# A change to a kernel

A Trainium2 kernel in raw Bass. Each change is traced through the code before it is run; then its result is given, and at the end why.

## The inputs

From the reference program:

~~~python
kernel_name = 'mk_flamingo_gated_d1_seqx_r4_667d55'
~~~

The reference program's inputs, by name, type and shape:

~~~text
x: float32 [8, 112, 256]
ctx_1024: float32 [8, 375, 256]
g_xattn: float32 [1]
g_ffn: float32 [1]
L0_xattn_Wq: float32 [256, 256]
L0_xattn_bq: float32 [256]
L0_xattn_Wk: float32 [256, 256]
L0_xattn_bk: float32 [256]
L0_xattn_Wv: float32 [256, 256]
L0_xattn_bv: float32 [256]
L0_xattn_Wo: float32 [256, 256]
L0_xattn_bo: float32 [256]
L0_ffn_gate_w: float32 [256, 8]
L0_ffn_gate_b: float32 [8]
L0_ffn_sw1: float32 [1, 256, 512]
L0_ffn_sb1: float32 [1, 512]
L0_ffn_sw2: float32 [1, 256, 256]
L0_ffn_sb2: float32 [1, 256]
L0_ffn_rw1: float32 [8, 256, 512]
L0_ffn_rb1: float32 [8, 512]
L0_ffn_rw2: float32 [8, 256, 256]
L0_ffn_rb2: float32 [8, 256]
~~~

## The kernel

This version passes the check below. Parts that the changes do not touch are left out, as marked.

~~~python
from contextlib import ExitStack
import concourse.bass as bass
from concourse import mybir
BF16 = mybir.dt.bfloat16
I32 = mybir.dt.int32
U32 = mybir.dt.uint32
F32 = mybir.dt.float32
F32R = mybir.dt.float32r
ALU = mybir.AluOpType
ACT = mybir.ActivationFunctionType
AX = mybir.AxisListType
B, S, D = 8, 112, 256
HEADS, HD = 16, 16
KC = D // 128
TOK = B * S
HALF = TOK // 2
G = 4
NG = HEADS // G
E = 9
ER = 8
F = 256
PIECES = 3
PW = 512
EPS = 1e-5
NEG = -1e30
LEAST = -3e38
PART = 128
TOP = 2
NT = TOP * TOK // PART + ER - 1
POOL_SUMS = (0, 3, 6)
XG = 4
NV = 4
def block_kernel(nc, x, ctxT, wqT, wkT, wvT, woT, bqk, bvo, gates, gate_w, gate_b, w_all, b_routed,
                 b1_shared, b2_shared, out):
    with ExitStack() as ctx:
        def sb(name, shape, dt=F32, scope=ctx):
            return scope.enter_context(nc.sbuf_tensor(name, shape, dt))
        def sem(name):
            return ctx.enter_context(nc.semaphore(name))
# ... lines 40 to 49 left out
        att = ctx.enter_context(ExitStack())
        qT = sb("qT", [128, KC, TOK], scope=att)
        kT = sb("kT", [128, KC, TOK], scope=att)
        wv_sb = sb("wv_sb", [128, KC, D], scope=att)
        wo_sb = sb("wo_sb", [128, KC, D], scope=att)
# ... lines 55 to 70 left out
        wk_sb = sb("wk_sb", [128, KC, D], scope=early)
        ctxT_sb = sb("ctxT_sb", [128, KC, TOK], scope=early)
        xhatT = sb("xhatT", [128, KC, HALF], scope=early)
        early.close()
        pT_sb = sb("pT_sb", [S, 2, G, S], scope=att)
# ... lines 76 to 95 left out
        both = sb("both", [S, 2 * B, ER], BF16)
        rank = sb("rank", [S, B, ER])
        before = sb("before", [S, S], BF16)
# ... lines 99 to 146 left out
        route = ctx.enter_context(ExitStack())
        x2T_hi = sb("x2T_hi", [128, KC, TOK], F32R, scope=route)
        x2T = sb("x2T", [128, KC, TOK], scope=route)
        x2T_lo = sb("x2T_lo", [128, KC, TOK], F32R, scope=route)
        g_sh = x2T
        gs_hi = sb("gs_hi", [128, KC, TOK], F32R, scope=route)
        gs_lo = sb("gs_lo", [128, KC, TOK], F32R, scope=route)
        abu = sb("abu", [128, 3 * HALF], scope=route)
        a_sh = [abu[:, 0:HALF], x2n_all[:, 0:HALF]]
        b_sh = [abu[:, HALF:2 * HALF], x2n_all[:, HALF:2 * HALF]]
        u_sh = [abu[:, 2 * HALF:3 * HALF], x2n_all[:, 2 * HALF:3 * HALF]]
        slot_hot = sb("slot_hot", [S, TOP * B, PART], F32R, scope=route)
        tile_val = sb("tile_val", [S, TOP * B, NV, NT], F32R, scope=route)
# ... lines 160 to 162 left out
        x_rows = nc.dram_tensor("x_rows", [TOK, D], F32, kind="Internal").ap()
        y_rows = nc.dram_tensor("y_rows", [TOP * TOK + NT * PART, D], F32, kind="Internal").ap()
        bank = [ctx.enter_context(nc.psum_tensor(f"bank{n}", [128, 512], F32)) for n in range(8)]
        def grid(t, p, n, w):
            return t[0:p, 0:n * w].rearrange("p (n w) -> p n w", n=n)
# ... lines 168 to 206 left out
        s_fc = sem("expert_consts_ready")
        s_x2hi, s_x2t32 = sem("x2T_hi_ready"), sem("x2T_ready")
        s_xr, s_hot, s_pos, s_cnt = sem("x_rows_stored"), sem("hot_ready"), sem("pos_ready"), sem("counts_ready")
        s_te, s_eh = sem("tile_experts_ready"), sem("e_hot_ready")
# ... lines 211 to 223 left out
        s_chain = sem("router_step")
        s_x2t, s_x2lo = sem("x2n_transposed"), sem("x2T_lo_ready")
        s_lg = sem("logits_ready")
        s_gexp = sem("gate_exp_ready")
# ... lines 228 to 233 left out
        def head_rows(h):
            return slice(HD * (h % 8), HD * (h % 8) + HD)
        @block.sync
        def _(sp):
            def load_x(n):
                half = slice(n * B // 2, (n + 1) * B // 2)
                sp.dma_start(x_sb[:, half, :], x[:, half, :]).then_inc(s_x[n], 16)
            def load_ctx(n):
                half = slice(n * HALF, (n + 1) * HALF)
                sp.dma_start(ctxT_sb[:, :, half], ctxT[:, :, half]).then_inc(s_ctx[n], 16)
            load_ctx(0)
# ... lines 245 to 254 left out
            def load_keys(p, h):
                g = h // G
                sp.dma_start(k_diag[head_rows(h), g::2, h % G, bass.ds(p % 2 * 2, 2), :],
                             kT[head_rows(h), :, bass.ds(p * (2 * S), 2 * S)]).then_inc(s_kd[g], 16)
            def load_weights(e, j):
                sp.wait_ge(s_wlo, PIECES * (e - 1) + j + 1)
                sp.dma_start(raw[:, j, :], w_all[bass.ds(PIECES * e + j, 1)].rearrange("a p n -> (a p) n"))\
                    .then_inc(s_raw[j], 16)
            def load_ahead(p, first=False, more=True):
                for b in range(2):
                    for g in range(NG):
                        if g:
                            load_weights(2 * p + 1 + b, g - 1)
                        if more and b == 0:
                            for h in (2 * g, 2 * g + 1):
                                if h % G == 0:
                                    if not first:
                                        sp.wait_ge(s_sc, NG * (2 * p - 1) + h // G + 3)
                                    sp.wait_ge(s_kd[h // G], 16 * G * (p + 1))
                                load_keys(p + 1, h)
# ... lines 275 to 294 left out
                sp.dma_start(x_rows.rearrange("(b s) d -> s b d", s=S)[:, half, :], x2n[:, half, :])\
                    .then_inc(s_xr, 16)
            sp.wait_ge(s_brow, 2)
            sp.wait_ge(s_fc, 1)
            sp.dma_start(bias[0:ER, :].bitcast(F32), b_hi[:, :].bitcast(F32)).then_inc(s_bias, 16)
            sp.dma_start(bias[ER:2 * ER, :].bitcast(F32), b_lo[:, :].bitcast(F32)).then_inc(s_bias, 16)
            for n in range(2):
                sp.wait_ge(s_yw[n], 16 * ((NT + 1 - n) // 2))
            for b in range(B):
                sp.dma_start(y_back[:, :, b, :],
                             y_rows[0:TOP * TOK, :].rearrange("(k b s) d -> s k b d", k=TOP, s=S)[:, :, b, :])\
                    .then_inc(s_yback[b], 16)
            for b in range(B):
                sp.wait_ge(s_fin[b], 1)
                sp.dma_start(out[b], acc[:, b, :]).then_inc(s_out, 16)
            sp.wait_ge(s_out, 16 * B)
        @block.gpsimd
        def _(pool):
            nc.gpsimd.memset(ident[:, :], 0.0).then_inc(s_const, 1)
            nc.gpsimd.memset(mask[:, :], 0.0).then_inc(s_const, 1)
            pool.wait_ge(s_const, 2)
            nc.gpsimd.affine_select(out=ident[:, :], in_=ident[:, :], compare_op=ALU.not_equal, fill=1.0,
                                    base=0, pattern=[[-1, 128]], channel_multiplier=1).then_inc(s_const, 1)
            nc.gpsimd.affine_select(out=mask[:, :], in_=mask[:, :], compare_op=ALU.is_ge, fill=NEG,
                                    base=0, pattern=[[-1, S]], channel_multiplier=1).then_inc(s_const, 1)
            nc.gpsimd.memset(k_diag[:, :, :, :, :], 0.0).then_inc(s_zero, 1)
            nc.gpsimd.memset(v_pad[:, :, :, :, :], 0.0).then_inc(s_const, 1)
            def split(e, j):
                    at = bass.ds(PW * (PIECES * e + j), PW)
                    pool.wait_ge(s_whi, PIECES * e + j + 1)
                    nc.gpsimd.tensor_tensor(w_lo[:, at], raw[:, j, :], w_hi[:, at], ALU.subtract)\
                        .then_inc(s_wlo, 1)
            def shift(b, g):
                pool.wait_ge(s_mk, NG * b + g + 1)
                nc.gpsimd.tensor_tensor(sc_sb[:, g % 2, :, :], sc_sb[:, g % 2, :, :],
                                        rowmax[:, g % 2, :].unsqueeze(2).to_broadcast([S, G, S]), ALU.subtract)\
                    .then_inc(s_sh, 1)
            with pool.Fori(0, B, 2) as b:
                for n in range(2):
                    for g in range(NG):
                        shift(b + n, g)
                        if g:
                            split(b + n, g - 1)
            for j in range(PIECES):
                split(E - 1, j)
            pool.wait_ge(s_wlo, PIECES * E)
            pool.wait_ge(s_x2, B)
            nc.gpsimd.memset(bias[:, :].bitcast(F32), 0.0).then_inc(s_fc, 1)
            small = dict(allow_small_or_imprecise_dtypes=True)
            nc.gpsimd.iota(rank[:, :, :], pattern=[[0, B], [1, ER]], base=-ER, channel_multiplier=0, **small)
            nc.gpsimd.iota(iota_j[:, :, :], pattern=[[0, ER], [PART, 7]], base=0, channel_multiplier=0, **small)
            nc.gpsimd.iota(iota_t[:, :, :], pattern=[[1, NT], [0, ER]], base=0, channel_multiplier=0, **small)
            nc.gpsimd.iota(iota_tok[:, :], pattern=[[1, NT]], base=0, channel_multiplier=0, **small)
            nc.gpsimd.iota(iota_p[:, :], pattern=[[1, PART]], base=0, channel_multiplier=0, **small)
            nc.gpsimd.iota(row8[:, :], pattern=[[0, 1]], base=0, channel_multiplier=1, **small).then_inc(s_fc, 1)
            nc.gpsimd.iota(dump[:, :], pattern=[[-PART, NT]], base=-TOP * TOK, channel_multiplier=-1, **small)
            nc.gpsimd.iota(vals[:, :, 1], pattern=[[S, TOP * B]], base=0, channel_multiplier=1, **small)
            nc.gpsimd.memset(vals[:, :, 0], 1.0)
            nc.gpsimd.memset(ones_b[:, :], 1.0)
            nc.gpsimd.memset(both[:, 0:B, :], 0.0)
            nc.gpsimd.memset(before[:, :], 1.0)
            nc.gpsimd.memset(less[:, :, :], 1.0).then_inc(s_fc, 1)
            pool.wait_ge(s_fc, 3)
            nc.gpsimd.affine_select(out=before[:, :], in_=before[:, :], compare_op=ALU.is_gt, fill=0.0,
                                    base=0, pattern=[[1, S]], channel_multiplier=-1)
            nc.gpsimd.affine_select(out=less[:, :, :], in_=less[:, :, :], compare_op=ALU.is_gt, fill=0.0,
                                    base=0, pattern=[[1, ER], [-1, ER]], channel_multiplier=0).then_inc(s_fc, 1)
            for n in range(2):
                for k in range(KC):
                    at = slice(n * HALF, (n + 1) * HALF)
                    pool.wait_ge(s_x2t32, 2 * n + k + 1)
                    pool.wait_ge(s_x2hi, 2 * n + k + 1)
                    nc.gpsimd.tensor_tensor(x2T_lo[:, k, at], x2T[:, k, at], x2T_hi[:, k, at], ALU.subtract)\
                        .then_inc(s_x2lo, 1)
            for n in range(2):
                for m in range(KC):
                    t = 2 * n + m
                    a, b, u, at = a_sh[t % 2], b_sh[t % 2], u_sh[t % 2], slice(n * HALF, (n + 1) * HALF)
                    pool.wait_ge(s_aa, t + 1)
                    nc.gpsimd.tensor_tensor(u, u, a, ALU.mult).then_inc(s_pu, 1)
                    pool.wait_ge(s_bb, t + 1)
                    pool.wait_ge(s_pu, t + 1)
                    nc.gpsimd.tensor_tensor(g_sh[:, m, at], u, b, ALU.mult).then_inc(s_gs, 1)
            def gather(t):
                if t >= XG:
                    pool.wait_ge(s_xtp, t - XG + 1)
                nc.gpsimd.indirect_dma_start(
                    xg[:, t % XG, :], None, x_rows, bass.IndirectOffsetOnAxis(ap=tok_i[:, t:t + 1], axis=0),
                    bounds_check=TOK - 1).then_inc(s_xg[t % XG], 16)
            def scatter(t):
                pool.wait_ge(s_yo, t + 1)
                nc.gpsimd.indirect_dma_start(
                    y_rows, bass.IndirectOffsetOnAxis(ap=row_i[:, t:t + 1], axis=0), ye[:, t % 2, :], None,
                    bounds_check=TOP * TOK + NT * PART - 1).then_inc(s_yw[t % 2], 16)
            pool.wait_ge(s_idx, 1)
            pool.wait_ge(s_xr, 32)
            pool.wait_ge(s_us, 8)
            for t in range(NT + XG + 1):
                if t < NT:
                    gather(t)
                if t > XG:
                    scatter(t - XG - 1)
            pool.wait_ge(s_xs, B)
            for n, b in enumerate(POOL_SUMS):
                pool.wait_ge(s_yback[b], 16)
                nc.gpsimd.tensor_tensor(acc[:, b, :], y_back[:, 0, b, :], y_back[:, 1, b, :], ALU.add)\
                    .then_inc(s_psum, 1)
                pool.wait_ge(s_psum, n + 1)
                nc.gpsimd.tensor_tensor(acc[:, b, :], acc[:, b, :], x_sb[:, b, :], ALU.add).then_inc(s_fin[b], 1)
        @block.tensor
        def _(pe):
            def keep_clock(n, ps=bank[7]):
                for _ in range(n):
                    nc.tensor.matmul(ps[:, 0:256], ident[:, :], ident[:, :].unsqueeze(1).to_broadcast([128, 2, 128]),
                                     start=True, stop=True)
            def project(ps, w, rhs, m, n):
                for k in range(KC):
                    last = nc.tensor.matmul(ps[:, 0:HALF], w[:, k, m * 128:(m + 1) * 128],
                                            rhs[:, k, n * HALF:(n + 1) * HALF], start=(k == 0), stop=(k == KC - 1))
                return last
            def keys(n):
                pe.wait_ge(s_ctx[n], 16)
                if n:
                    pe.wait_ge(s_xts, KC)
                for m in range(KC):
                    project(bank[2 * n + m], wk_sb, ctxT_sb, m, n).then_inc(s_k, 1)
            def turn_xhat(n):
                for b in range(4 * n, 4 * n + 4):
                    pe.wait_ge(s_xh, b + 1)
                    for k in range(KC):
                        mm = nc.tensor.transpose(bank[2 * n + 2 + k][:, (b % 4) * S:(b % 4 + 1) * S],
                                                 xhat[:, b, k * 128:(k + 1) * 128], ident[0:S, 0:S])
                mm.then_inc(s_xt, 1)
            def queries(n):
                pe.wait_ge(s_xts, KC * (n + 1))
                for m in range(KC):
                    if n:
                        pe.wait_ge(s_kt, KC + m + 1)
                    project(bank[4 - 2 * n + m], wq_sb, xhatT, m, 0).then_inc(s_q, 1)
            def values(p):
                if p >= 2:
                    pe.wait_ge(s_vs, p - 1)
                for b in (2 * p, 2 * p + 1):
                    for k in range(KC):
                        mm = nc.tensor.matmul(bank[6 + p % 2][0:S, (b % 2) * D:(b % 2 + 1) * D],
                                              ctxT_sb[:, k, b * S:(b + 1) * S], wv_sb[:, k, :],
                                              start=(k == 0), stop=(k == KC - 1))
                mm.then_inc(s_v, 1)
            pe.wait_ge(s_const, 3)
            keep_clock(4)
            pe.wait_ge(s_wk, 16)
            keys(0)
# ... lines 447 to 452 left out
            def scores(b, g, first):
                if g % 2 == 0:
                    pe.wait_ge(s_qn[g // 2], b + 1)
                pe.wait_ge(s_kd[g % 2], 16 * G * (b // 2 + 1))
                if not (first and g < 2):
                    pe.wait_ge(s_mk, NG * b + g - 1)
                nc.tensor.matmul(sc_ps[g % 2], q_now[:, g // 2, :],
                                 k_diag[:, g, :, bass.ds(b % 4, 1), :].rearrange("p h o s -> p h (o s)"),
                                 start=True, stop=True).then_inc(s_sc, 1)
            def turn(b, g, first):
                pe.wait_ge(s_ex, NG * b + g + 1)
                if not (first and g < 2):
                    pe.wait_ge(s_pts, NG * b + g - 1)
                for h in range(G):
                    mm = nc.tensor.transpose(pT_ps[g % 2][:, h, :], probs[:, g, h, :], ident[0:S, 0:S])
                mm.then_inc(s_pt, 1)
# ... lines 469 to 481 left out
            def turn_rsum(b, first):
                pe.wait_ge(s_re, b + 1)
                if not first:
                    pe.wait_ge(s_rts, b)
                for k in range(KC):
                    mm = nc.tensor.transpose(rT_ps[:, k, :],
                                             rexp[:, 8 * k:8 * k + 8, :].rearrange("p a d -> p (a d)"),
                                             ident[0:S, 0:S])
                mm.then_inc(s_rt, 1)
            def out_proj(b, first):
                pe.wait_ge(s_on, b + 1)
                if first:
                    pe.wait_ge(s_wo, 16)
                    pe.wait_ge(s_vs, B // 2)
                else:
                    pe.wait_ge(s_yb, b)
                for k in range(KC):
                    mm = nc.tensor.matmul(y_ps, oT_sb[:, k, :], wo_sb[:, k, :], start=(k == 0), stop=(k == KC - 1))
                mm.then_inc(s_y, 1)
            def attend(i, now=True, more=True, last=True, second=False, third=False):
                for g in range(NG):
                    if now and g:
                        scores(i, g, False)
                    if not now and g == 1:
                        keep_clock(4)
                    if last and g == 1:
                        out_proj(i - 2, third)
                    turn(i - 1, g, second)
                    if g:
                        pv(i - 1, g - 1, second)
                turn_rsum(i - 1, second)
                if more:
                    scores(i + 1, 0, False)
                pv(i - 1, NG - 1, second)
            pe.wait_ge(s_kt, KC)
            scores(0, 0, True)
            keys(1)
            pe.wait_ge(s_qt, KC)
            turn_xhat(1)
            scores(0, 1, True)
            scores(0, 2, True)
            queries(1)
            scores(0, 3, True)
            values(2)
            values(3)
            pe.wait_ge(s_qt, 2 * KC)
            scores(1, 0, False)
            attend(1, last=False, second=True)
            attend(2, third=True)
            with pe.Fori(3, B - 1) as i:
                attend(i)
            attend(B - 1, more=False)
            attend(B, now=False, more=False)
            keep_clock(2)
            out_proj(B - 1, False)
            pe.wait_ge(s_pts, NG * B)
            def turn_x2(b):
                pe.wait_ge(s_xh, B + b + 1)
                for k in range(KC):
                    mm = nc.tensor.transpose(bank[2 * (b // 4) + k][:, (b % 4) * S:(b % 4 + 1) * S],
                                             x2n[:, b, k * 128:(k + 1) * 128], ident[0:S, 0:S])
                return mm
            def logits(b):
                pe.wait_ge(s_x2t32, KC * (b // 4 + 1))
                for k in range(KC):
                    mm = nc.tensor.matmul(lg_ps[:, b, :], x2T[:, k, b * S:(b + 1) * S], gw_sb[:, k, :],
                                          start=False, stop=(b == B - 1 and k == KC - 1))
                return mm
            for b in range(4):
                mm = turn_x2(b)
            mm.then_inc(s_x2t, 1)
            keep_clock(2)
            pe.wait_ge(s_gl, 32)
            pe.wait_ge(s_yb, B)
            nc.tensor.matmul(lg_ps, ident[0:1, 0:1].to_broadcast([1, S]),
                             gb_row[:, :].unsqueeze(1).to_broadcast([1, B, ER]), start=True, stop=False)
            for b in range(4):
                logits(b)
            for b in range(4, B):
                mm = turn_x2(b)
            mm.then_inc(s_x2t, 1)
            keep_clock(2)
            for b in range(4, B):
                mm = logits(b)
            mm.then_inc(s_lg, 1)
            SHARED = (E - 1) * PIECES * PW
            def shared_up(n, between=None):
                pe.wait_ge(s_x2lo, 2 * (n + 1))
                for m in range(KC):
                    for half in range(2):
                        if between and m and half:
                            between()
                        if n == 0:
                            pe.wait_ge(s_x2hi, 4)
                        else:
                            pe.wait_ge(s_bb if half else s_aa, m + 1)
                        for k in range(KC):
                            at = SHARED + k * PW + half * F + m * 128
                            terms = ((w_hi, x2T_hi), (w_hi, x2T_lo), (w_lo, x2T_hi))
                            for i, (w, xt) in enumerate(terms):
                                mm = nc.tensor.matmul(bank[2 * m + half][:, 0:HALF], w[:, at:at + 128],
                                                      xt[:, k, n * HALF:(n + 1) * HALF],
                                                      start=(k == 0 and i == 0), stop=(k == KC - 1 and i == 2))
                        mm.then_inc(s_us, 1)
            def count_pairs():
                pe.wait_ge(s_fc, 4)
                pe.wait_ge(s_hot, 1)
                for b in range(B):
                    mm = nc.tensor.matmul(cnt_ps, ones_b[:, :], both[:, B + b, :], start=(b == 0), stop=(b == B - 1))
                mm.then_inc(s_cnt, 1)
                nc.tensor.matmul(pos_ps, before[:, :], both[:, B:, :], start=True, stop=False)
                for back in range(1, B):
                    mm = nc.tensor.matmul(pos_ps, ones_b[:, 0:S], both[:, B - back:2 * B - back, :],
                                          start=False, stop=(back == B - 1))
                mm.then_inc(s_pos, 1)
            pe.wait_ge(s_wlo, PIECES * E)
            shared_up(0, between=count_pairs)
            shared_up(1)
            def shared_down(n):
                pe.wait_ge(s_gsl, 2 * (n + 1))
                for p in (2 * n, 2 * n + 1):
                    if p == 3:
                        pe.wait_ge(s_idx, 1)
                    for b in (2 * p, 2 * p + 1):
                        ps = bank[4 + p][0:S, (b % 2) * D:(b % 2 + 1) * D]
                        t = slice(b * S, (b + 1) * S)
                        for k in range(KC):
                            at = SHARED + KC * PW + k * D
                            terms = ((gs_hi, w_hi), (gs_hi, w_lo), (gs_lo, w_hi))
                            for i, (g, w) in enumerate(terms):
                                mm = nc.tensor.matmul(ps, g[:, k, t], w[:, at:at + D],
                                                      start=(k == 0 and i == 0), stop=(k == KC - 1 and i == 2))
                    mm.then_inc(s_ys, 1)
            pe.wait_ge(s_slot, 1)
            shared_down(0)
            pe.wait_ge(s_tv, 2)
            for kb in range(TOP * B):
                mm = nc.tensor.matmul(map_ps, slot_hot[:, kb, :], tile_val[:, kb, :, :],
                                      start=(kb == 0), stop=(kb == TOP * B - 1))
            mm.then_inc(s_map, 1)
            shared_down(1)
            def split_product(ps, par, sel, parts_hi, parts_lo, col, width, bias_at):
                nc.tensor.matmul(ps, sel[:, par, :].to_broadcast([128, 128]), bias[:, bias_at:bias_at + width],
                                 start=True, stop=False)
                for k in range(KC):
                    rh = w_hi[:, bass.ds(col + k * width, width)]
                    rl = w_lo[:, bass.ds(col + k * width, width)]
                    nc.tensor.matmul(ps, parts_hi[:, par, k, :], rh, start=False, stop=False)
                    nc.tensor.matmul(ps, parts_hi[:, par, k, :], rl, start=False, stop=False)
                    mm = nc.tensor.matmul(ps, parts_lo[:, par, k, :], rh, start=False, stop=(k == KC - 1))
                return mm
            def turn_x(t, n, first):
                par = n % 2
                pe.wait_ge(s_xg[n], (t // XG + 1) * 16)
                if not first:
                    pe.wait_ge(s_xtl, t - 1)
                for k in range(KC):
                    mm = nc.tensor.transpose(xt_ps[par][:, k, :], xg[:, n, k * 128:(k + 1) * 128], ident[:, :])
                mm.then_inc(s_xtp, 1)
            def up(t, par, col, first):
                pe.wait_ge(s_xtl, t + 1)
                if not first:
                    pe.wait_ge(s_gg, t - 1)
                split_product(h_ps[par][:, :], par, sel_up, xT_hi, xT_lo, col, 2 * F, 0).then_inc(s_h, 1)
            def turn_g(t, par, first):
                pe.wait_ge(s_gg, t + 1)
                if not first:
                    pe.wait_ge(s_gtl, t - 1)
                for k in range(2):
                    mm = nc.tensor.transpose(gt_ps[par][:, k, :], gg[:, par, k * 128:(k + 1) * 128], ident[:, :])
                mm.then_inc(s_gt, 1)
            def down(t, par, col, first):
                pe.wait_ge(s_gtl, t + 1)
                if not first:
                    pe.wait_ge(s_yo, t - 1)
                split_product(ye_ps[par][:, 0:D], par, sel_down, gT_hi, gT_lo, col + 2 * PW, D, 2 * F).then_inc(s_ye, 1)
            def column(t):
                return pe.value_load(tile_col[0:1, bass.ds(t, 1)], min_val=0, max_val=(ER - 1) * PIECES * PW)
            def tile_step(t, n, at, first=False, second=False, third=False, more=True):
                par = n % 2
                if more:
                    turn_x(t + 1, (n + 1) % XG, first)
                up(t, par, at[n] if n in at else column(t), first or second)
                if more and n + 1 < XG:
                    at[n + 1] = column(t + 1)
# ... lines 667 to 670 left out
                if not (first or second):
                    down(t - 2, par, at[n - 2] if n - 2 in at else column(t - 2), third)
            keep_clock(3, bank[1])
            pe.wait_ge(s_bias, 32)
            pe.wait_ge(s_te, 2)
            turn_x(0, 0, True)
            keep_clock(1, bank[1])
            at = {0: column(0)}
            tile_step(0, 0, at, first=True)
# ... lines 680 to 692 left out
        def _(act):
# ... lines 694 to 696 left out
            def root(lo, hi, nth):
                act.wait_ge(s_stats, nth)
                nc.scalar.activation(std[:, lo:hi], std[:, lo:hi], ACT.Sqrt).then_inc(s_std, 1)
            root(0, B // 2, 1)
            act.wait_ge(s_bqk, 16)
            def take_keys(n):
                for m in range(KC):
                    act.wait_ge(s_k, 2 * n + m + 1)
                    nc.scalar.activation(kT[:, m, n * HALF:(n + 1) * HALF], bank[2 * n + m][:, 0:HALF], ACT.Identity,
                                         bias=bqk_sb[:, 1, m:m + 1]).then_inc(s_kt, 1)
            def take_xhatT(n):
                act.wait_ge(s_xt, n + 1)
                if n:
                    act.wait_ge(s_q, KC)
                for k in range(KC):
                    nc.scalar.activation(xhatT[:, k, :], bank[2 * n + 2 + k][:, 0:HALF],
                                         ACT.Copy).then_inc(s_xts, 1)
            def take_queries(b, k, first=False):
                if not first:
                    act.wait_ge(s_sc, NG * (b - 1) + 2 * k + 2)
                nc.scalar.activation(q_now[:, k, :], qT[:, k, bass.ds(b * S, S)], ACT.Copy).then_inc(s_qn[k], 1)
            def take_qT(n):
                for m in range(KC):
                    if n == 0 and m:
                        act.wait_ge(s_qt, 1)
                        take_queries(0, 0, first=True)
                    act.wait_ge(s_q, 2 * n + m + 1)
                    nc.scalar.activation(qT[:, m, n * HALF:(n + 1) * HALF], bank[4 - 2 * n + m][:, 0:HALF],
                                         ACT.Identity, bias=bqk_sb[:, 0, m:m + 1]).then_inc(s_qt, 1)
            def take_values(b):
                for par in range(2):
                    ins = nc.scalar.activation(
                        v_pad[:, :, par, par, :],
                        v_sb[:, bass.ds(b, 1), :].rearrange("p o (a q d) -> p (o a) q d", q=2, d=HD)[:, :, par, :],
                        ACT.Copy)
                ins.then_inc(s_vp, 1)
            def exps(b, g, first):
                act.wait_ge(s_sh, NG * b + g + 1)
                if not first:
                    act.wait_ge(s_pt, NG * (b - 1) + g + 1)
                    act.wait_ge(s_sum, NG * (b - 1) + g + 1)
                nc.scalar.activation(probs[:, g, :, :], sc_sb[:, g % 2, :, :], ACT.Exp, scale=HD ** -0.5)\
                    .then_inc(s_ex, 1)
            def take_pT(b, g, first):
                act.wait_ge(s_pt, NG * b + g + 1)
                if not (first and g < 2):
                    act.wait_ge(s_pv, NG * b + g - 1)
                nc.scalar.activation(pT_sb[:, g % 2, :, :], pT_ps[g % 2], ACT.Copy).then_inc(s_pts, 1)
            def round_weights(e, j):
                act.wait_ge(s_raw[j], 16 * (e + 1))
                nc.scalar.activation(w_hi[:, bass.ds(PW * (PIECES * e + j), PW)], raw[:, j, :], ACT.Copy)\
                    .then_inc(s_whi, 1)
            def take_rT(b, first):
                act.wait_ge(s_rt, b + 1)
                if not first:
                    act.wait_ge(s_on, b)
                nc.scalar.activation(rT_sb[:, :, :], rT_ps, ACT.Copy).then_inc(s_rts, 1)
            def attend(i, now=True, before=True, more=True, first=False, second=False):
                for g in range(NG):
                    if before:
                        take_pT(i - 1, g, second)
                    if g == NG - 1 and before:
                        take_rT(i - 1, second)
                    if g == 0 and before:
                        exps(i - 1, NG - 1, second)
                    if g and now:
                        exps(i, g - 1, first)
                    if g >= 2 and more:
                        take_queries(i + 1, g - 2)
                    if g < PIECES:
                        round_weights(i, g)
                if before:
                    act.wait_ge(s_pv, NG * i)
                if now:
                    take_values(i)
            take_keys(0)
            root(B // 2, B, 2)
            take_xhatT(0)
            act.wait_ge(s_gates, 16)
            nc.scalar.activation(tanh_gate[:, :], gate_cols[:, :], ACT.Tanh).then_inc(s_tg, 1)
            take_qT(0)
            act.wait_ge(s_qt, KC)
            take_queries(0, 1, first=True)
            take_keys(1)
            take_xhatT(1)
            exps(0, 0, True)
            round_weights(0, 0)
            exps(0, 1, True)
            round_weights(0, 1)
            take_queries(1, 0)
            take_qT(1)
            exps(0, 2, True)
            round_weights(0, 2)
            take_queries(1, 1)
            act.wait_ge(s_vs, B // 2)
            act.wait_ge(s_const, 5)
            act.wait_ge(s_qt, 2 * KC)
            take_values(0)
            attend(1, second=True)
            with act.Fori(2, B - 1) as i:
                attend(i)
            attend(B - 1, more=False)
            attend(B, now=False, more=False)
            nc.scalar.preload_act_table(ACT.Sqrt)
            root(0, B - 1, 3)
            def take_x2T(n):
                act.wait_ge(s_x2t, n + 1)
                for k in range(KC):
                    src, at = bank[2 * n + k][:, 0:HALF], slice(n * HALF, (n + 1) * HALF)
                    nc.scalar.activation(x2T[:, k, at], src, ACT.Copy).then_inc(s_x2t32, 1)
            def round_x2T(n):
                for k in range(KC):
                    src, at = bank[2 * n + k][:, 0:HALF], slice(n * HALF, (n + 1) * HALF)
                    nc.scalar.activation(x2T_hi[:, k, at], src, ACT.Copy).then_inc(s_x2hi, 1)
            take_x2T(0)
            root(B - 1, B, 4)
            round_x2T(0)
            take_x2T(1)
            nc.scalar.preload_act_table(ACT.Exp)
            round_x2T(1)
            act.wait_ge(s_b, 48)
            nc.scalar.activation(b1s_half[:, :], b1s[:, 0:KC], ACT.Copy, scale=0.5).then_inc(s_tha, 1)
            act.wait_ge(s_gexp, 1)
            nc.scalar.activation(pg[:, :, :], pg[:, :, :], ACT.Exp).then_inc(s_gexp, 1)
            act.wait_ge(s_tha, 1)
            def shared_parts(t):
                m, a, b, u = t % 2, a_sh[t % 2], b_sh[t % 2], u_sh[t % 2]
                act.wait_ge(s_us, 2 * t + 1)
                if t == 1:
                    act.wait_ge(s_xr, 32)
                if t >= 2:
                    act.wait_ge(s_gs, t - 1)
                nc.scalar.activation(b, bank[2 * m][:, 0:HALF], ACT.Tanh, bias=b1s_half[:, m:m + 1],
                                     scale=0.5).then_inc(s_tha, 1)
                nc.scalar.activation(a, bank[2 * m][:, 0:HALF], ACT.Identity, bias=b1s_half[:, m:m + 1],
                                     scale=0.5)
                act.wait_ge(s_tha, t + 2)
                nc.scalar.activation(u, b, ACT.Copy, bias=1.0).then_inc(s_aa, 1)
                act.wait_ge(s_us, 2 * t + 2)
                act.wait_ge(s_aa, t + 1)
                nc.scalar.activation(b, bank[2 * m + 1][:, 0:HALF], ACT.Identity,
                                     bias=b1s[:, KC + m:KC + m + 1]).then_inc(s_bb, 1)
            def shared_high(t):
                m, at = t % 2, slice(t // 2 * HALF, (t // 2 + 1) * HALF)
                act.wait_ge(s_gs, t + 1)
                nc.scalar.activation(gs_hi[:, m, at], g_sh[:, m, at], ACT.Copy).then_inc(s_gsh, 1)
            shared_parts(0)
            for t in range(1, 4):
                shared_parts(t)
                shared_high(t - 1)
            shared_high(3)
            def take_x(t, par, first):
                act.wait_ge(s_xtp, t + 1)
                if not first:
                    act.wait_ge(s_h, t - 1)
                nc.scalar.activation(xT_hi[:, par, :, :], xt_ps[par], ACT.Copy).then_inc(s_xth, 1)
            def tanh_a(t, par, first):
                act.wait_ge(s_h, t + 1)
                if not first:
                    act.wait_ge(s_ug, t - 1)
                nc.scalar.activation(th[:, par, :], h_ps[par][:, 0:F], ACT.Tanh, scale=0.5).then_inc(s_th, 1)
            def take_g(t, par, first):
                act.wait_ge(s_gt, t + 1)
                if not first:
                    act.wait_ge(s_ye, t - 1)
                nc.scalar.activation(gT_hi[:, par, :, :], gt_ps[par], ACT.Copy).then_inc(s_gth, 1)
            def weigh(t, par, first):
                act.wait_ge(s_ye, t + 1)
                if not first:
                    act.wait_ge(s_yw[par], (t // 2) * 16)
                nc.scalar.activation(ye[:, par, :], ye_ps[par][:, 0:D], ACT.Copy, scale=slot_w[:, bass.ds(t, 1)])\
                    .then_inc(s_yo, 1)
            def tile_step(t, par, first=False, second=False, third=False, fourth=False, more=True, now=True):
                if now:
                    if more:
                        take_x(t + 1, 1 - par, first)
                    tanh_a(t, par, first or second)
                if not first:
                    take_g(t - 1, 1 - par, second or third)
                if not (first or second):
                    weigh(t - 2, par, third or fourth)
            act.wait_ge(s_idx, 1)
# ... lines 879 to 892 left out
        def _(dve):
            def variances(lo, hi, before):
                for b in range(lo, hi):
                    dve.wait_ge(s_st, before + b - lo + 1)
                    nc.vector.bn_aggr(meanvar[:, b, :], stats[:, b, :]).then_inc(s_st2, 1)
                dve.wait_ge(s_st2, before + hi - lo)
                nc.vector.tensor_scalar(std[:, lo:hi], meanvar[:, lo:hi, 1], EPS, None, ALU.add).then_inc(s_stats, 1)
            def inverses(lo, hi, nth):
                dve.wait_ge(s_std, nth)
                nc.vector.reciprocal(rstd[:, lo:hi], std[:, lo:hi]).then_inc(s_rstd, 1)
                dve.wait_ge(s_rstd, nth)
            def scale(src, dst, lo, hi):
                for b in range(lo, hi):
                    nc.vector.tensor_scalar(dst[:, b, :], src[:, b, :], meanvar[:, b, 0:1], rstd[:, b:b + 1],
                                            ALU.subtract, ALU.mult).then_inc(s_xh, 1)
# ... lines 908 to 917 left out
            def add_bv(p):
                dve.wait_ge(s_v, p + 1)
                nc.vector.tensor_tensor(v_sb[:, 2 * p:2 * p + 2, :], grid(bank[6 + p % 2], S, 2, D),
                                        bvo_sb[:, 0:1, :].to_broadcast([S, 2, D]), ALU.add).then_inc(s_vs, 1)
            def mask_scores(g):
                for h in range(G):
                    ins = nc.vector.tensor_tensor_reduce(
                        out=sc_sb[:, g % 2, h, :], in0=sc_ps[g % 2][:, h, :], in1=mask[:, :], scale=1.0,
                        scalar=LEAST, op0=ALU.add, op1=ALU.max, accum_out=rowmax[:, g % 2, h:h + 1])
                ins.then_inc(s_mk, 1)
            def sum_probs(b, g):
                dve.wait_ge(s_ex, NG * b + g + 1)
                nc.vector.tensor_reduce(sums[:, G * g:G * g + G], probs[:, g, :, :], AX.X, ALU.add)\
                    .then_inc(s_sum, 1)
            def recip_sums(b, first):
                dve.wait_ge(s_sum, NG * (b + 1))
                nc.vector.reciprocal(rsum[:, :], sums[:, :]).then_inc(s_rs, 1)
            def spread_sums(b, first):
                dve.wait_ge(s_rs, b + 1)
                if not first:
                    dve.wait_ge(s_rt, b)
                nc.vector.tensor_copy(rexp[:, :, :], rsum[:, :].unsqueeze(2).to_broadcast([S, HEADS, HD]))\
                    .then_inc(s_re, 1)
            def norm_outputs(b, first):
                dve.wait_ge(s_rts, b + 1)
                dve.wait_ge(s_pv, NG * (b + 1))
                if not first:
                    dve.wait_ge(s_y, b)
                nc.vector.tensor_tensor(oT_sb[:, :, :], oT_ps, rT_sb[:, :, :], ALU.mult).then_inc(s_on, 1)
            def add_bo(b):
                dve.wait_ge(s_y, b + 1)
                nc.vector.tensor_tensor(y_sb[:, :], y_ps, bvo_sb[:, 1, :], ALU.add).then_inc(s_yb, 1)
            def residual(b):
                dve.wait_ge(s_yb, b + 1)
                xb = x_sb[:, bass.ds(b, 1), :].rearrange("p o d -> p (o d)")
                nc.vector.scalar_tensor_tensor(out=xb, in0=y_sb[:, :], scalar=tanh_gate[0:S, 0:1], in1=xb,
                                               op0=ALU.mult, op1=ALU.add).then_inc(s_x2, 1)
            def take_stats(b):
                at = bass.ds(b, 1)
                dve.wait_ge(s_x2, b + 1)
                nc.vector.bn_stats(stats[:, at, :].rearrange("p o d -> p (o d)"),
                                   x_sb[:, at, :].rearrange("p o d -> p (o d)")).then_inc(s_st, 1)
            def attend(i, now=True, before=True, last=True, first=False, second=False):
                for g in range(NG):
                    if now:
                        dve.wait_ge(s_sc, NG * i + g + 1)
                    if g == 2 and before:
                        spread_sums(i - 1, second)
                    if now and g >= 2:
                        sum_probs(i, g - 2)
                    elif before and g < 2:
                        sum_probs(i - 1, g + 2)
                    if now:
                        mask_scores(g)
                    if g == 1 and before:
                        recip_sums(i - 1, second)
                    if g == 2 and last:
                        add_bo(i - 2)
                    if g == 3 and last:
                        residual(i - 2)
                if now and before:
                    norm_outputs(i - 1, second)
                if last:
                    take_stats(i - 2)
            dve.wait_ge(s_tg, 1)
            dve.wait_ge(s_const, 4)
            add_bv(0)
            add_bv(1)
            for g in range(NG):
                dve.wait_ge(s_sc, g + 1)
                if g >= 2:
                    sum_probs(0, g - 2)
                mask_scores(g)
            add_bv(2)
            add_bv(3)
            attend(1, last=False, second=True)
            with dve.Fori(2, B) as i:
                attend(i)
            attend(B, now=False)
            variances(0, B - 1, B)
            norm_outputs(B - 1, False)
            inverses(0, B - 1, 3)
            scale(x_sb, x2n, 0, 4)
            add_bo(B - 1)
            residual(B - 1)
            take_stats(B - 1)
            variances(B - 1, B, 2 * B - 1)
            scale(x_sb, x2n, 4, B - 1)
            inverses(B - 1, B, 4)
            scale(x_sb, x2n, B - 1, B)
            dve.wait_ge(s_b, 48)
            nc.vector.tensor_copy(b_hi[:, :], b_raw[:, :]).then_inc(s_brow, 1)
            dve.wait_ge(s_brow, 1)
            nc.vector.tensor_tensor(b_lo[:, :], b_raw[:, :], b_hi[:, :], ALU.subtract).then_inc(s_brow, 1)
            steps = [0]
            def step(ins):
                steps[0] += 1
                ins.then_inc(s_chain, 1)
                dve.wait_ge(s_chain, steps[0])
            def over_e(t):
                return t.unsqueeze(2).to_broadcast([S, B, ER])
            dve.wait_ge(s_fc, 4)
            step(nc.vector.tensor_scalar(late[:, 0:1], row8[:, :], ER - 0.5, -float(ER), ALU.is_ge, ALU.mult))
            step(nc.vector.tensor_tensor(row8[:, :], row8[:, :], late[:, 0:1], ALU.add))
            dve.wait_ge(s_lg, 1)
            step(nc.vector.tensor_reduce(gsum[:, :], lg_ps, AX.X, ALU.max))
            nc.vector.tensor_tensor(pg[:, :, :], lg_ps, over_e(gsum[:, :]), ALU.subtract).then_inc(s_gexp, 1)
            dve.wait_ge(s_gexp, 2)
            step(nc.vector.scalar_tensor_tensor(out=eq[:, :, :], in0=pg[:, :, :], scalar=1.0, in1=rank[:, :, :],
                                                op0=ALU.is_equal, op1=ALU.mult))
            step(nc.vector.tensor_reduce(first[:, :], eq[:, :, :], AX.X, ALU.min))
            step(nc.vector.tensor_tensor(hot[:, 0, :, :], eq[:, :, :], over_e(first[:, :]), ALU.is_equal))
            step(nc.vector.scalar_tensor_tensor(out=pg2[:, :, :], in0=hot[:, 0, :, :], scalar=-4.0,
                                                in1=pg[:, :, :], op0=ALU.mult, op1=ALU.add))
            step(nc.vector.tensor_reduce(top[:, 1, :], pg2[:, :, :], AX.X, ALU.max))
            step(nc.vector.tensor_tensor(eq[:, :, :], pg2[:, :, :], over_e(top[:, 1, :]), ALU.is_equal))
            step(nc.vector.tensor_tensor(eq[:, :, :], eq[:, :, :], rank[:, :, :], ALU.mult))
            step(nc.vector.tensor_reduce(first[:, :], eq[:, :, :], AX.X, ALU.min))
            step(nc.vector.tensor_tensor(hot[:, 1, :, :], eq[:, :, :], over_e(first[:, :]), ALU.is_equal))
            nc.vector.tensor_tensor(both[:, B:, :], hot[:, 0, :, :], hot[:, 1, :, :], ALU.add).then_inc(s_hot, 1)
            step(nc.vector.tensor_reduce(gsum[:, :], pg[:, :, :], AX.X, ALU.add))
            step(nc.vector.reciprocal(top[:, 0, :], gsum[:, :]))
            step(nc.vector.tensor_tensor(top[:, 1, :], top[:, 1, :], top[:, 0, :], ALU.mult))
            KB = TOP * B
            top16 = top[:, :, :].rearrange("p k b -> p (k b)")
            step(nc.vector.tensor_copy(top_hi[:, :], top16))
            nc.vector.tensor_copy(vals[:, :, 2], top_hi[:, :].bitcast(F32))
            nc.vector.tensor_tensor(vals[:, :, 3], top16, top_hi[:, :].bitcast(F32), ALU.subtract)
            def shared_low(t):
                m, at = t % 2, slice(t // 2 * HALF, (t // 2 + 1) * HALF)
                dve.wait_ge(s_gsh, t + 1)
                nc.vector.tensor_tensor(gs_lo[:, m, at], g_sh[:, m, at], gs_hi[:, m, at], ALU.subtract)\
                    .then_inc(s_gsl, 1)
            dve.wait_ge(s_cnt, 1)
            step(nc.vector.tensor_tensor(cnt_gt[:, :, :], iota_j[:, :, :],
                                         cnt_ps.unsqueeze(2).to_broadcast([128, ER, 7]), ALU.is_lt))
            step(nc.vector.tensor_reduce(tiles[:, :], cnt_gt[:, :, :], AX.X, ALU.add))
            step(nc.vector.tensor_tensor(t_less[:, :, :], less[:, :, :],
                                         tiles[:, :].unsqueeze(1).to_broadcast([128, ER, ER]), ALU.mult))
            step(nc.vector.tensor_reduce(tile0[:, :], t_less[:, :, :], AX.X, ALU.add))
            dve.wait_ge(s_pos, 1)
            step(nc.vector.scalar_tensor_tensor(out=slots[:, :, :],
                                                in0=tile0[0:S, :].unsqueeze(1).to_broadcast([S, B, ER]),
                                                scalar=float(PART), in1=pos_ps, op0=ALU.mult, op1=ALU.add))
            for k in range(TOP):
                last = nc.vector.tensor_tensor(slot_e[:, k, :, :], hot[:, k, :, :], slots[:, :, :], ALU.mult)
            step(last)
            nc.vector.tensor_reduce(slot[:, :], slot_e[:, :, :, :].rearrange("p k b e -> p (k b) e"), AX.X, ALU.add)\
                .then_inc(s_slot, 1)
            dve.wait_ge(s_slot, 1)
            step(nc.vector.tensor_scalar(slot_ti[:, :], slot[:, :], PART / 2 - 0.5, 1.0 / PART, ALU.subtract, ALU.mult))
            step(nc.vector.tensor_copy(slot_t[:, :], slot_ti[:, :]))
            step(nc.vector.scalar_tensor_tensor(out=slot_p[:, :], in0=slot_t[:, :], scalar=-float(PART),
                                                in1=slot[:, :], op0=ALU.mult, op1=ALU.add))
            step(nc.vector.tensor_tensor(eq_t[:, :, :], iota_tok[:, :].unsqueeze(1).to_broadcast([S, KB, NT]),
                                         slot_t[:, :].unsqueeze(2).to_broadcast([S, KB, NT]), ALU.is_equal))
            nc.vector.tensor_tensor(tile_val[:, :, :, :], eq_t[:, :, :].unsqueeze(2).to_broadcast([S, KB, NV, NT]),
                                    vals[:, :, :].unsqueeze(3).to_broadcast([S, KB, NV, NT]), ALU.mult).then_inc(s_tv, 1)
            shared_low(0)
            shared_low(1)
            nc.vector.tensor_tensor(slot_hot[:, :, :], iota_p[:, :].unsqueeze(1).to_broadcast([S, KB, PART]),
# ... lines 1079 to 1088 left out
            step(nc.vector.tensor_copy(smap[:, :, :], map_ps))
            nc.vector.tensor_scalar(late[:, :], smap[:, 1, :], TOK - 0.5, -float(TOK), ALU.is_ge, ALU.mult)
            step(nc.vector.scalar_tensor_tensor(out=empty[:, :], in0=smap[:, 0, :], scalar=1.0, in1=dump[:, :],
                                                op0=ALU.subtract, op1=ALU.mult))
# ... lines 1093 to 1103 left out
            def add_shared(b):
                at = bass.ds(b * D, D)
                nc.vector.scalar_tensor_tensor(out=x_flat[:, at], in0=x2n_all[0:S, at], scalar=tanh_gate[0:S, 1:2],
                                               in1=x_flat[:, at], op0=ALU.mult, op1=ALU.add).then_inc(s_xs, 1)
            def take_x(t, par, first):
                if not first:
                    dve.wait_ge(s_h, t - 1)
                nc.vector.tensor_copy(sel_up[:, par, :], e_hot[:, bass.ds(t, 1)])
                dve.wait_ge(s_xth, t + 1)
                nc.vector.tensor_tensor(xT_lo[:, par, :, :], xt_ps[par], xT_hi[:, par, :, :], ALU.subtract)\
                    .then_inc(s_xtl, 1)
            def gate(t, par, first):
                dve.wait_ge(s_th, t + 1)
                nc.vector.scalar_tensor_tensor(out=ug[:, par, :], in0=th[:, par, :], scalar=1.0,
                                               in1=h_ps[par][:, 0:F], op0=ALU.add, op1=ALU.mult).then_inc(s_ug, 1)
                dve.wait_ge(s_ug, t + 1)
                if not first:
                    dve.wait_ge(s_gt, t - 1)
                nc.vector.scalar_tensor_tensor(out=gg[:, par, :], in0=ug[:, par, :], scalar=0.5,
                                               in1=h_ps[par][:, F:2 * F], op0=ALU.mult, op1=ALU.mult).then_inc(s_gg, 1)
            def take_g(t, par, first=False):
                if not first:
                    dve.wait_ge(s_ye, t - 1)
                nc.vector.tensor_copy(sel_down[:, par, :], e_hot[:, bass.ds(t, 1)])
                dve.wait_ge(s_gth, t + 1)
                nc.vector.tensor_tensor(gT_lo[:, par, :, :], gt_ps[par], gT_hi[:, par, :, :], ALU.subtract)\
                    .then_inc(s_gtl, 1)
            def tile_step(t, par, first=False, second=False, third=False, more=True):
                if more:
                    take_x(t + 1, 1 - par, first)
                gate(t, par, first or second)
                if not first:
                    take_g(t - 1, 1 - par, second or third)
# ... lines 1137 to 1156 left out
def kernel(**inputs):
# ... lines 1158 to 1160 left out
    def rows(a):
        return np.ascontiguousarray(a.reshape(KC, 128, -1).transpose(1, 0, 2))
# ... lines 1163 to 1166 left out
    w2 = w2.reshape(E, 1, KC, 128, D).transpose(0, 1, 3, 2, 4).reshape(E, 1, 128, KC * D)
    ctx = a["ctx_1024"][:, :S, :].transpose(2, 0, 1).reshape(D, TOK)
    arrays = {
        "x": np.ascontiguousarray(a["x"].transpose(1, 0, 2)),
# ... lines 1171 to 1184 left out
    aps = [nc.dram_tensor(f"in_{n}", v.shape, F32, kind="ExternalInput").ap() for n, v in arrays.items()]
    out = nc.dram_tensor("out", (B, S, D), F32, kind="ExternalOutput").ap()
# ... lines 1187 to 1190 left out
~~~

## The check

Each version is built for the chip and then run in the instruction-level simulator with its race detector on. The run must end, and the outputs must be finite and agree with the reference within bounds. A version can fail by a data race, a semaphore race, a deadlock, NaN or inf, wrong values, a read of memory that it has not written, or a refusal by the build. The simulator fills memory that was never written with NaN and refuses most reads of bytes that still belong to an earlier tile.

## Change 1, to the kernel above

~~~diff
--- before.py
+++ after.py
@@ -555,13 +555,12 @@
             pe.wait_ge(s_yb, B)
             nc.tensor.matmul(lg_ps, ident[0:1, 0:1].to_broadcast([1, S]),
                              gb_row[:, :].unsqueeze(1).to_broadcast([1, B, ER]), start=True, stop=False)
-            for b in range(4):
-                logits(b)
+            logits(0)
+            logits(1)
             for b in range(4, B):
                 mm = turn_x2(b)
             mm.then_inc(s_x2t, 1)
-            keep_clock(2)
-            for b in range(4, B):
+            for b in range(2, B):
                 mm = logits(b)
             mm.then_inc(s_lg, 1)
             SHARED = (E - 1) * PIECES * PW
@@ -801,7 +800,7 @@
             root(0, B - 1, 3)
             def take_x2T(n):
                 act.wait_ge(s_x2t, n + 1)
-                for k in range(KC):
+                for k in range(1 if n else KC):
                     src, at = bank[2 * n + k][:, 0:HALF], slice(n * HALF, (n + 1) * HALF)
                     nc.scalar.activation(x2T[:, k, at], src, ACT.Copy).then_inc(s_x2t32, 1)
             def round_x2T(n):
@@ -1005,6 +1004,8 @@
             scale(x_sb, x2n, 4, B - 1)
             inverses(B - 1, B, 4)
             scale(x_sb, x2n, B - 1, B)
+            dve.wait_ge(s_x2t, 2)
+            nc.vector.tensor_copy(x2T[:, 1, HALF:TOK], bank[3][:, 0:HALF]).then_inc(s_x2t32, 1)
             dve.wait_ge(s_b, 48)
             nc.vector.tensor_copy(b_hi[:, :], b_raw[:, :]).then_inc(s_brow, 1)
             dve.wait_ge(s_brow, 1)
~~~

### Trace

1. The hunks in order.
- PE: `logits(0)` and `logits(1)` run before the second group of transposes, and `logits(2..7)` after it. One `keep_clock(2)` on `bank[7]` is removed. Touches `lg_ps`, `x2T`, `bank[2]`, `bank[3]`, `s_x2t`, `s_lg`.
- ACT: `take_x2T(1)` runs for k=0 only, so ACT increments `s_x2t32` three times instead of four.
- DVE: after the last `scale`, a wait `s_x2t >= 2`, then `tensor_copy(x2T[:, 1, HALF:TOK], bank[3][:, 0:HALF])` with one increment of `s_x2t32`.

2. PE order. `logits(b)` waits `s_x2t32 >= KC * (b // 4 + 1)`: 2 for b=0..3, 4 for b=4..7. The b order 0..7 is unchanged, `start=True` sits only on the `gb_row` matmul, and the stop stays at b=7, k=1. Does the moved transpose group clear the bits of `lg_ps`? The transposes for b=4..7 write `bank[2]` and `bank[3]`. They ran between logits groups before too, with the group in `lg_ps` open both times. The line defining `lg_ps` is left out, but the change does not move it to another bank. The removed `keep_clock` carried no wait or increment.

3. Deadlock? DVE waits `s_x2t >= 2`. PE makes the second increment after `turn_x2(7)`, which needs `s_xh >= 16`; the last of those comes from `scale(x_sb, x2n, B - 1, B)`, above the new wait. PE also needs `s_yb >= 8` (from `add_bo(B - 1)`, earlier on DVE) and `s_x2t32 >= 2` (from ACT's `take_x2T(0)`, which needs only `s_x2t >= 1`). ACT's `root(B - 1, B, 4)` needs the fourth `s_stats`, also earlier on DVE. The total on `s_x2t32` is 2 + 1 + 1 = 4, so waits for 4 can be met. No cycle.

4. Operand and bytes. DVE reads 448 fp32 columns from one PSUM bank and writes fp32 SBUF: legal. Columns HALF:TOK of k=1 are the half that ACT no longer writes. The read of `bank[3]` follows PE's `s_x2t` increment, attached to the last transpose. Is `x2T` space still live from `att`? PE's second `s_x2t` follows its wait for ACT's first two `s_x2t32` increments, so DVE starts after ACT's attention work as well.

5. The semaphore now has two producers. ACT increments 1 and 2 precede DVE's increment, because `logits(0)` waits for 2 before PE can issue the second `s_x2t` increment. The remaining two are ACT's `x2T[:, 0, HALF:]` and DVE's `x2T[:, 1, HALF:]`. Both wait for `s_x2t >= 2`, and nothing orders one against the other. Which waits see the value 3?

6. Pool: `pool.wait_ge(s_x2t32, 2 * n + k + 1)`. Values by trip: (0,0) 1, (0,1) 2, (1,0) 3, (1,1) 4. At (1,0) the wait is for 3, meant to say that ACT's k=0 half has landed. DVE's increment can bring the count to 3 first, and so can ACT's. The wait is therefore met by different increments: DVE's copy says nothing about `x2T[:, 0, HALF:]`.

7. Does the next wait rescue it? `s_x2hi >= 3` comes from `round_x2T(1)` k=0 on ACT, queued behind the k=0 copy into `x2T`. The Trainium skill's PSUM page describes the ScalarE queue as strict FIFO, so the data read is likely to be valid and the value right. That protects the bytes, not the meaning of the wait for 3, which remains ambiguous. PE's wait for 4 needs all four increments and is unambiguous.

8. PSUM sharing. ACT still runs `round_x2T(1)` k=1, reading `bank[3]`, with no wait on DVE's copy from `bank[3]`. The Trainium skill's PSUM page counts two engines reading one bank and quadrant at the same time as a collision. By timing, ACT first does the k=0 copy, the Exp table load and the k=0 rounding, so overlap with a DVE copy started at the same point is unlikely though not excluded. PE's later write to `bank[3]` in `shared_up(0)` follows logits' wait for 4, so it is ordered after DVE's read.

9. Weighing. Values and progress appear sound. The ambiguous wait for 3 exists on every schedule, since the two increments are unordered; the read-read overlap on `bank[3]` depends on timing. The forecast is a semaphore race on `s_x2t32` at Pool's (n=1, k=0) wait, with a bank conflict on `bank[3]` as the second candidate.

Verdict before the run: it fails with a semaphore race (chance of passing: 14 in 100).

### Result

The version failed with a data race.

~~~text
PsumBankConflict: PSUM bank conflict (core 0): Activation READ(bank3) and the earlier DVE READ(bank3) both use PSUM bank 3, partitions 0-31, and nothing orders them: the earlier instruction is DVE instruction #389 and engine Activation is only synchronized with DVE instructions through #388.
Prior Instruction I-2838 : DVE TensorCopy wait:S[x2n_transposed]>=2 out=[dt.float32@x2T_set+1344:[[1792, 128], [1, 448]]] in=[dt.float32@bank3_set:[[512, 128], [1, 448]]]  update:S[x2T_ready]++1
Current Instruction I-2418 : ACT Activation out=[dt.float32r@x2T_hi_set+1344:[[1792, 128], [1, 448]]] in=[dt.float32@bank3_set:[[512, 128], [1, 448]], 0, 1, 0] func=ActivationFunctionType.Copy  update:S[x2T_hi_ready]++1
~~~

## Trying a fix

Step 8 found it: I-2418 is ACT's `round_x2T(1)` k=1, I-2838 DVE's `tensor_copy`, both reading `bank3`; ACT knows DVE only through #388, the copy is #389. ACT must wait for `s_x2t32` 4. Step 6's Pool wait for 3 is raised to 4 too.

~~~diff
--- before.py
+++ after.py
@@ -363,5 +363,5 @@
                 for k in range(KC):
                     at = slice(n * HALF, (n + 1) * HALF)
-                    pool.wait_ge(s_x2t32, 2 * n + k + 1)
+                    pool.wait_ge(s_x2t32, KC * (n + 1))
                     pool.wait_ge(s_x2hi, 2 * n + k + 1)
                     nc.gpsimd.tensor_tensor(x2T_lo[:, k, at], x2T[:, k, at], x2T_hi[:, k, at], ALU.subtract)\
@@ -807,4 +807,6 @@
                 for k in range(KC):
                     src, at = bank[2 * n + k][:, 0:HALF], slice(n * HALF, (n + 1) * HALF)
+                    if n and k:
+                        act.wait_ge(s_x2t32, 2 * KC)
                     nc.scalar.activation(x2T_hi[:, k, at], src, ACT.Copy).then_inc(s_x2hi, 1)
             take_x2T(0)
~~~

A count of 4 needs ACT's three increments and DVE's one, so ACT's read of `bank3` follows DVE's, and no wait for 3 remains. Pool's and PE's waits for 2 are safe: the later increments follow the two counted. DVE's copy needs nothing from ACT beyond `root(B - 1, B, 4)`, already issued, so no cycle arises. The remaining risk is a hidden conflict at left-out lines. Chance of passing: 88 in 100.

The patched version passed the check.

The pass shows that both waits together clear the reported fault and deadlock nothing; it was not run on a chip. The Pool edit was not tested alone, and at n=0, k=0 its wait for 2 asks for more than the bytes read there need, although the wait on `s_x2hi` after it already follows ACT's second copy in queue order. ACT's k=1 rounding can no longer overlap DVE's copy. The forecast's "nothing from ACT beyond" omits `take_x2T(0)`, needed through PE's `logits(0)`; it also precedes the new wait.

## Why change 1 failed

The rule is the check's, as its message states it: two engines that use one PSUM bank and the same partitions must be ordered, reads included. The PSUM page of the Trainium skill gives the ground, since simultaneous reads collide. Before the change ACT made both reads itself, in queue order.

On a chip the reads collide only if they overlap, with error 1004 and mostly wrong data. ACT's k=0 copy, table preload and k=0 rounding come first, so overlap is unlikely, but nothing excludes it; not run.

The trace in hindsight. Step 8 had the exact pair and wrote "with no wait on DVE's copy from `bank[3]`", then discounted it as "unlikely though not excluded". Step 9 ranked it second because it "depends on timing". That was the error: the check objects because nothing orders the reads, and that absence holds on every schedule, just like the ambiguous wait ranked first. The printed code showed it: in the failing version `round_x2T` contains no wait, and `take_x2T` waits only on `s_x2t`, which PE increments.

Steps 5 and 6 are sound about `s_x2t32`: at (n=1, k=0) Pool's wait for 3 can be met by ACT's or DVE's increment, and the one left uncounted is ordered neither after that wait nor after all the counted ones. No message confirms that this is reported as a semaphore race, because the run ended on the bank conflict. The patched version does not have it: Pool waits for `KC * (n + 1)`, that is 2 and 4, and 4 needs every increment.

To carry over. When one of several accesses to a PSUM bank moves to another engine, list the accesses left behind and find a wait, or a chain of waits, between each and the moved one. Two accesses from different engines to one bank and one 32-partition quadrant, reads included, fail this check when nothing orders them, however far apart their usual timing puts them.
